# Recommendation scoring with gathered embeddings, attention weights and a three-layer MLP

A Trainium2 kernel in Tile, and a series of changes to it. Each change is traced through the code, then its result is given.

The kernel walks 1104 pairs of chunks, 512 samples of one field each. For every chunk `fetch` brings four blocks of 128 embedding rows, transposes them on PE and writes the columns to rotating `uTs` and `quTs` entries; `hidden` and `attend` read them in later steps, and `gate` and `top1` work on what those leave. Most blocks come by indirect DMA on the GpSimd queue, but slot 3 of selected chunks is copied row by row from the SP and Activation queues into `ring`. Tile orders the pooled tiles by their reads and writes. For `ring`, the landing of rows is counted by hand: 128 copies add 16 each to a semaphore and PE waits for the running total, while a buffer's refill is held behind the transposes that read it.

## The inputs

The reference program's inputs, by name, type and shape:

~~~text
r_batch_user: int32 [16384, 69]
r_batch_label: int32 [16384, 1]
L0_rec_emb: float32 [100001, 96]
L0_rec_W1: float32 [384, 64]
L0_rec_b1: float32 [64]
L0_rec_a1: float32 [64]
L0_rec_W2: float32 [64, 16]
L0_rec_b2: float32 [16]
L0_rec_W3: float32 [16, 1]
L0_rec_b3: float32 [1]
L0_rec_Wf1: float32 [1056, 200]
L0_rec_bf1: float32 [200]
L0_rec_af1: float32 [200]
L0_rec_Wf2: float32 [200, 80]
L0_rec_bf2: float32 [80]
L0_rec_af2: float32 [80]
L0_rec_Wf3: float32 [80, 1]
L0_rec_bf3: float32 [1]
L0_rec_window: float32 [10, 69]
~~~

## The kernel

This version passes the check below.

~~~python
from contextlib import ExitStack
import numpy as np
import concourse.bass as bass
import concourse.tile as tile
from concourse import mybir
from concourse._compat import with_exitstack
from concourse.masks import make_identity
F32 = mybir.dt.float32
I32 = mybir.dt.int32
U8 = mybir.dt.uint8
AF = mybir.ActivationFunctionType
ALU = mybir.AluOpType
PSUM = bass.MemoryType.PSUM
P = 128
B, F, E, G = 16384, 69, 96, 10
ITEM_NUM = 100000
H1, H2 = 64, 16
D1, D2 = 200, 80
DH = D1 // 2
BLK = 512
NBLK = B // BLK
NQ = BLK // P
NT = F * NQ
NCOL = NT + NQ
NPAIR = NBLK * F // 2
S_DICE = float(1.0 / np.sqrt(1.0 + 1e-9))
S_BN = float(1.0 / np.sqrt(1.0 + 1e-5))
NIDS = 4
NUT, NQUT = 12, 8
CLOSE = 9
HALVES = slice(0, BLK // 2), slice(BLK // 2, BLK)
NV = 4
PER_BANK = 512 // F
ROW_BYTES = 4 * E
SLOT = 3
SP_STEPS = 5.5
SP_FIRST = 8
SP_AHEAD = 14
SP_CHUNKS = [2 * (int(SP_STEPS * s) + SP_FIRST) + 1 for s in range(199)]
SP_RING = 6
ACT_ROWS = 20
ACT_FIRST = 4
ACT_GROUP = 3
ACT_AHEAD = 5
ACT_CHUNKS = [2 * ((s + 1) * P // ACT_ROWS + ACT_AHEAD) for s in range(170)]
ACT_RING = 6
SINGLES = SP_CHUNKS + ACT_CHUNKS
NSB = (len(SINGLES) + P - 1) // P
NSEM = 6
RING_BYTES = 4096
def chunk_of(c):
    return divmod(c, F)
class Pack:
    def __init__(self, **shapes):
        self.places, self.width = {}, 0
        for name, (row, n, m) in shapes.items():
            self.places[name] = slice(row, row + n), slice(self.width, self.width + m)
            self.width += m
    def of(self, tile, name):
        p, c = self.places[name]
        return tile[p, c]
    def fill(self, **values):
        t = np.zeros((P, self.width), np.float32)
        for name, v in values.items():
            p, c = self.places[name]
            t[p, c] = v
        return t
NEAR = Pack(
    W1=(0, E, 4 * H1),
    b1=(E, 1, H1),
    a1=(0, P, 1),
    W2T=(0, H2, 2 * H1),
    W3=(0, H2, 1),
    b2=(0, H2, 1),
    b3=(0, P, 1),
)
FAR = Pack(
    Wq=(0, E, D1),
    Wf2=(0, DH, 2 * D2),
    Wf3=(0, D2, 1),
    bf1=(0, DH, 2),
    af1=(0, DH, 2),
    bf2=(0, D2, 1),
    af2=(0, D2, 1),
    bf3=(0, P, 1),
)
FIELDS = Pack(
    Wg=(0, P, D1 // NV * E),
    window=(0, P, F),
)
@with_exitstack
def rec_kernel(
    ctx: ExitStack,
    tc: tile.TileContext,
    idx0: bass.AP,
    idx: bass.AP,
    emb: bass.AP,
    rows: bass.AP,
    single_rows: bass.AP,
    near: bass.AP,
    far: bass.AP,
    fields: bass.AP,
    out: bass.AP,
    ring: bass.AP,
):
    nc = tc.nc
    row_bytes = rows.bitcast(U8).rearrange("(o n) k -> o (n k)", o=1)
    const = ctx.enter_context(tc.tile_pool(name="const", bufs=1))
    ipool = ctx.enter_context(tc.tile_pool(name="ipool", bufs=2))
    upool = ctx.enter_context(tc.tile_pool(name="upool", bufs=12))
    ypool = ctx.enter_context(tc.tile_pool(name="ypool", bufs=4))
    ppool = ctx.enter_context(tc.tile_pool(name="ppool", bufs=6))
    bpool = ctx.enter_context(tc.tile_pool(name="bpool", bufs=2))
    xpool = ctx.enter_context(tc.tile_pool(name="xpool", bufs=1))
    ids = {0: const.tile([P, NCOL], I32, name="ids0")}
    nc.sync.dma_start(out=ids[0], in_=idx0)
    def load_ids(n):
        t = ipool.tile([P, NIDS, NCOL], I32, tag="ids", name=f"ids{n}")
        nc.sync.dma_start(out=t.rearrange("p b n -> p (b n)"), in_=idx[(n - 1) // NIDS])
        for k in range(NIDS):
            ids[n + k] = t[:, k, :]
    offsets = const.tile([P, NSB, P], I32, name="offsets")
    nc.sync.dma_start(out=offsets.rearrange("p b r -> p (b r)"), in_=single_rows)
    nc.vector.tensor_scalar(offsets, offsets, 3, None, ALU.mult)
    nc.vector.tensor_scalar(offsets, offsets, 7, None, ALU.logical_shift_left)
    wn = const.tile([P, NEAR.width], F32, name="wn")
    nc.sync.dma_start(out=wn, in_=near)
    wf = const.tile([P, FAR.width], F32, name="wf")
    nc.sync.dma_start(out=wf, in_=far)
    wv = const.tile([P, FIELDS.width], F32, name="wv")
    nc.sync.dma_start(out=wv, in_=fields)
    ident = const.tile([P, P], F32, name="ident")
    make_identity(nc, ident)
    w1 = NEAR.of(wn, "W1").rearrange("e (k h) -> e k h", h=H1)
    Cq = const.tile([E + 1, H1], F32, name="Cq")
    nc.vector.tensor_add(Cq[0:E, :], w1[:, 0, :], w1[:, 2, :])
    nc.vector.tensor_copy(Cq[E : E + 1], NEAR.of(wn, "b1"))
    AW = const.tile([P, H1], F32, name="AW")
    nc.vector.memset(AW[E:P, :], 0.0)
    nc.vector.tensor_copy(AW[E:P, 0 : H1 // 2], ident[E:P, E:P])
    nc.vector.tensor_sub(AW[0:E], w1[:, 1, :], w1[:, 2, :])
    BW = const.tile([P, H1], F32, name="BW")
    nc.vector.memset(BW[E:P, :], 0.0)
    nc.vector.tensor_copy(BW[E:P, H1 // 2 : H1], ident[E:P, E:P])
    nc.vector.tensor_copy(BW[0:E], w1[:, 3, :])
    uTs = [const.tile([P, BLK], F32, name=f"uT{i}") for i in range(NUT)]
    quTs = [const.tile([P, BLK], F32, name=f"quT{i}") for i in range(NQUT)]
    cT = const.tile([P, 2, BLK], F32, name="cT")
    qTs = []
    for i in range(2):
        t = const.tile([E + 1, BLK], F32, name=f"qT{i}")
        nc.vector.memset(t[E : E + 1, :], 1.0)
        qTs.append(t)
    a1c = NEAR.of(wn, "a1")
    na1c = const.tile([P, 1], F32, name="na1c")
    nc.vector.tensor_scalar(na1c, a1c, -1.0, 1.0, ALU.mult, ALU.add)
    w3 = NEAR.of(wn, "W3")
    w3b = const.tile([H2, E], F32, name="w3b")
    nc.vector.tensor_copy(w3b, w3.to_broadcast([H2, E]))
    b2m = const.tile([H2, P], F32, name="b2m")
    nc.vector.tensor_copy(b2m, NEAR.of(wn, "b2").to_broadcast([H2, P]))
    vrep = const.tile([P, E], F32, name="vrep")
    bb = const.tile([P, 1], F32, name="bb")
    wq = FAR.of(wf, "Wq")
    wf2 = FAR.of(wf, "Wf2").rearrange("e (k n) -> e k n", n=D2)
    wf3 = FAR.of(wf, "Wf3")
    bf1c = [FAR.of(wf, "bf1")[:, i : i + 1] for i in range(2)]
    af1c = [FAR.of(wf, "af1")[:, i : i + 1] for i in range(2)]
    bf2c = FAR.of(wf, "bf2")
    af2c = FAR.of(wf, "af2")
    bf3c = FAR.of(wf, "bf3")
    res = const.tile([P, NBLK * NQ], F32, name="res")
    def dice_weights(b, a, name):
        sb, sa, sna = (const.tile(list(b.shape), F32, name=f"{name}_{k}") for k in range(3))
        nc.vector.tensor_scalar_mul(sb, b, S_BN * S_DICE)
        nc.vector.tensor_scalar_mul(sa, a, S_BN)
        nc.vector.tensor_scalar(sna, a, -S_BN, S_BN, ALU.mult, ALU.add)
        return sb, sa, sna
    dice1 = [dice_weights(b, a, f"dice1_{i}") for i, (b, a) in enumerate(zip(bf1c, af1c))]
    dice2 = dice_weights(bf2c, af2c, "dice2")
    with tc.tile_pool(name="prep_ps", bufs=1, space=PSUM) as pps:
        pv = pps.tile([P, E], F32, name="pv")
        nc.tensor.matmul(pv, NEAR.of(wn, "W2T"), w3b, start=True, stop=True)
        nc.vector.tensor_copy(vrep, pv)
        pb = pps.tile([P, 1], F32, name="pb")
        nc.tensor.matmul(pb, b2m, w3, start=True, stop=True)
        nc.vector.tensor_add(bb, pb, NEAR.of(wn, "b3"))
    ps_tr = ctx.enter_context(tc.tile_pool(name="ps_tr", bufs=2, space=PSUM))
    ps_h = ctx.enter_context(tc.tile_pool(name="ps_h", bufs=2, space=PSUM))
    ps_x = ctx.enter_context(tc.tile_pool(name="ps_x", bufs=2, space=PSUM))
    ps_p = ctx.enter_context(tc.tile_pool(name="ps_p", bufs=1, space=PSUM))
    V = const.tile([E, F, D1], F32, name="V")
    wg = FIELDS.of(wv, "Wg").rearrange("p (n e) -> p n e", e=E)
    window = FIELDS.of(wv, "window")
    def field_weights(k):
        x, q = divmod(k, NV)
        x0, x1 = x * PER_BANK, min((x + 1) * PER_BANK, D1 // NV)
        pv = ps_x.tile([E, PER_BANK, F], F32, tag="x", name=f"pV{k}")[:, 0 : x1 - x0, :]
        at = slice(32 * q, 32 * q + G)
        for x in range(x0, x1):
            nc.tensor.matmul(pv[:, x - x0, :], wg[at, x, :], window[at], start=True, stop=True)
        copy = nc.scalar.copy if k % 2 else nc.vector.tensor_copy
        n = q * (D1 // NV)
        copy(V[:, :, n + x0 : n + x1], pv.rearrange("e n f -> e f n"))
    def gather(table, dst, index):
        nc.gpsimd.indirect_dma_start(
            out=dst,
            out_offset=None,
            in_=table,
            in_offset=bass.IndirectOffsetOnAxis(ap=index, axis=0),
        )
    def call(f, *args):
        return lambda: f(*args)
    places = {}
    class Singles:
        def __init__(self, name, engine, kind, chunks, first, buffers, group):
            self.name, self.engine, self.kind, self.group = name, engine, kind, group
            self.chunks, self.first, self.buffers = chunks, first, buffers
            self.sems = [tc.alloc_semaphore(f"{name}{k}") for k in range(NSEM)]
            self.given = [0] * NSEM
        def load(self, s, start):
            i, stop = self.first + s, min(P, start + self.group)
            _, values = nc.values_load_multi_w_load_instructions(
                offsets[i % P : i % P + 1, i // P, start:stop],
                engines=[self.kind],
                min_val=0,
                max_val=ITEM_NUM * ROW_BYTES,
                skip_runtime_bounds_check_because="offsets of rows of the table",
            )
            self.values = dict(enumerate(values, start))
        def fetch(self, s, start, stop):
            b, k = self.buffers[s % len(self.buffers)], s % NSEM
            for r in range(start, stop):
                if r % self.group == 0:
                    self.load(s, r)
                d = self.engine.dma_start(
                    out=ring[r : r + 1, b], in_=row_bytes[:, bass.ds(self.values[r], ROW_BYTES)]
                ).then_inc(self.sems[k], 16)
                tc.no_tile_sem_insts.add(d.ins.name)
                tc.declare_no_dep(d.ins, group=f"ring{b}", reason="a buffer's readers have waited for its rows")
                fresh.setdefault(b, []).append(d.ins)
            if stop == P:
                for ins in fresh.pop(b):
                    tc.add_to_no_dep_group(f"ring{b}", ins)
                self.given[k] += 16 * P
                places[self.chunks[s]] = b, self.sems[k], self.given[k]
    fresh = {}
    def single(c, t):
        return places.get(c) if t == SLOT else None
    def wait_for_single(c, t):
        if single(c, t):
            nc.tensor.wait_ge(*single(c, t)[1:])
    def read_rows(op, out, u, c, t, other, **how):
        at = single(c, t)
        ins = op(out, ring[:, at[0]].bitcast(F32) if at else u[:, 4 * (c % 2) + t, :], other, **how)
        if at:
            tc.declare_no_dep(ins.ins, group=f"ring{at[0]}", reason="waited for by semaphore")
    def head_gather(n):
        q = bpool.tile([P, NQ, E], F32, tag="q", name=f"q{n}")
        for k in range(NQ):
            gather(emb, q[:, k, :], ids[n][:, NT + k : NT + k + 1])
        return q
    def head_turn(n, q):
        pq = ps_x.tile([E, BLK], F32, tag="x", name=f"pq{n}")
        for k in range(NQ):
            nc.tensor.transpose(pq[:, k * P : (k + 1) * P], q[:, k, :], ident)
        nc.vector.tensor_copy(qTs[n % 2][0:E, 0:BLK], pq)
    def head_rows(n):
        for h in range(2):
            pc = ps_x.tile([P, BLK], F32, tag="x", name=f"pc{n}_{h}")
            nc.tensor.matmul(
                pc[E:P, :], Cq[:, h * H1 // 2 : (h + 1) * H1 // 2], qTs[n % 2], start=True, stop=True
            )
            nc.vector.tensor_copy(cT[E:P, h, :], pc[E:P])
    def label_rows(c):
        k = c % F
        places = [(uTs, NUT), (quTs, NQUT)]
        return [
            lambda t=t, h=h, m=m: nc.scalar.copy(t[c % m][E:P, :], cT[E:P, h, :])
            for h, (t, m) in enumerate(places)
            if k < m
        ]
    def fetch(i, between={}):
        u = upool.tile([P, 8, E], F32, tag="u", name=f"u{i}")
        for j in range(2):
            c = 2 * i + j
            n, k = chunk_of(c)
            ptr = ps_tr.tile([E, BLK], F32, tag="tr", name=f"ptr{c}")
            for t in range(NQ):
                for work in between.get((j, t), ()):
                    work()
                if single(c, t):
                    wait_for_single(c, t)
                else:
                    gather(rows, u[:, 4 * j + t, :], ids[n][:, 4 * k + t : 4 * k + t + 1])
                read_rows(nc.tensor.transpose, ptr[:, t * P : (t + 1) * P], u, c, t, ident)
            nc.vector.tensor_copy(uTs[c % NUT][0:E], ptr)
            nc.vector.tensor_tensor(quTs[c % NQUT][0:E], ptr, qTs[n % 2][0:E], ALU.mult)
    def hidden(i):
        ph = ps_h.tile([P, BLK], F32, tag="h", name=f"ph{i}")
        sums = [(2 * i + j, ph[j * H1 : (j + 1) * H1, :]) for j in range(2)]
        for c, p in sums:
            nc.tensor.matmul(p, AW, uTs[c % NUT], start=True, stop=False)
        for c, p in sums:
            nc.tensor.matmul(p, BW, quTs[c % NQUT], start=False, stop=True)
        y = ypool.tile([P, BLK], F32, tag="y", name=f"y{i}")
        nc.scalar.activation(y, ph, AF.Sigmoid, scale=S_DICE)
        phs[i], ys[i] = ph, y
    def gate(i):
        nc.scalar.activation(ys[i], ys[i], AF.Identity, bias=a1c, scale=na1c)
        nc.vector.tensor_mul(ys[i], phs.pop(i), ys[i])
    def attend(c):
        i, j = divmod(c, 2)
        pa = ps_x.tile([E, BLK], F32, tag="x", name=f"pa{c}")
        at = slice(j * H1, (j + 1) * H1)
        nc.tensor.matmul(pa, vrep[at], ys[i][at], start=True, stop=True)
        pres[c] = ppool.tile([E, BLK], F32, tag="pre", name=f"pre{c}")
        nc.vector.scalar_tensor_tensor(pres[c], pa, bb[0:E], uTs[c % NUT][0:E], ALU.add, ALU.mult)
    def top1(c):
        n, k = chunk_of(c)
        if k == 0:
            p1s[n] = [ps_p.tile([DH, BLK], F32, tag=f"p{h}", name=f"p1_{n}_{h}") for h in range(2)]
            for h, p in enumerate(p1s[n]):
                nc.tensor.matmul(p, wq[:, h * DH : (h + 1) * DH], qTs[n % 2][0:E], start=True, stop=False)
        pre = pres.pop(c)
        for h, p in enumerate(p1s[n]):
            nc.tensor.matmul(p, V[:, k, h * DH : (h + 1) * DH], pre, start=False, stop=(k == F - 1))
    def top1_last(n):
        for s in HALVES:
            for k in (F - 2, F - 1):
                for h, p in enumerate(p1s[n]):
                    weights = V[:, k, h * DH : (h + 1) * DH]
                    nc.tensor.matmul(p[:, s], weights, pres[n * F + k][:, s], start=False, stop=(k == F - 1 and s is HALVES[1]))
    def top1_gates(n):
        x1s[n] = xpool.tile([DH, 2, BLK], F32, tag="x1", name=f"x1_{n}")
        gs = [xpool.tile([DH, BLK], F32, tag=f"g{h}", name=f"g1_{n}_{h}") for h in range(2)]
        def first(h):
            nc.scalar.activation(gs[h], p1s[n][h], AF.Sigmoid, bias=dice1[h][0], scale=S_BN * S_DICE)
        def second(h):
            _, sa, sna = dice1[h]
            nc.scalar.activation(gs[h], gs[h], AF.Identity, bias=sa, scale=sna)
            nc.vector.scalar_tensor_tensor(x1s[n][:, h, :], p1s[n][h], bf1c[h], gs[h], ALU.add, ALU.mult)
        return [call(f, h) for f in (first, second) for h in range(2)]
    def top2(n):
        x2 = xpool.tile([D2, BLK], F32, tag="x2", name=f"x2_{n}")
        g2 = xpool.tile([DH, BLK], F32, tag="g0", name=f"g2_{n}")[0:D2]
        p2 = ps_x.tile([D2, BLK], F32, tag="x", name=f"p2_{n}")
        for i in range(2):
            nc.tensor.matmul(p2, wf2[:, i, :], x1s[n][:, i, :], start=(i == 0), stop=(i == 1))
        x2s[n] = x2
        sb, sa, sna = dice2
        def first():
            nc.scalar.activation(g2, p2, AF.Sigmoid, bias=sb, scale=S_BN * S_DICE)
        def second():
            nc.scalar.activation(g2, g2, AF.Identity, bias=sa, scale=sna)
            nc.vector.scalar_tensor_tensor(x2, p2, bf2c, g2, ALU.add, ALU.mult)
        return [first, second]
    def top3(n):
        x2 = x2s.pop(n)
        p3 = ps_x.tile([P, NQ], F32, tag="x", name=f"p3_{n}")
        for k in range(NQ):
            nc.tensor.matmul(p3[:, k : k + 1], x2[:, k * P : (k + 1) * P], wf3, start=True, stop=True)
        nc.vector.tensor_scalar(res[:, n * NQ : (n + 1) * NQ], p3, bf3c, None, ALU.add)
    def store(n0, n1):
        p4 = ps_x.tile([n1 - n0, P], F32, tag="x", name=f"p4_{n0}")
        nc.tensor.transpose(p4, res[:, n0:n1], ident)
        r = ypool.tile([P, BLK], F32, tag="y", name=f"r{n0}")[0 : n1 - n0, 0:P]
        nc.vector.tensor_copy(r, p4)
        nc.sync.dma_start(out=out[n0 * P : n1 * P].rearrange("(m p) o -> m (p o)", p=P), in_=r)
    def finish():
        n = NBLK - 1
        x1 = xpool.tile([DH, 2, BLK], F32, tag="x1", name="x1_last")
        g1 = [xpool.tile([DH, BLK], F32, tag=f"g{h}", name=f"g1_last_{h}") for h in range(2)]
        x2 = xpool.tile([D2, BLK], F32, tag="x2", name="x2_last")
        g2 = ypool.tile([P, BLK], F32, tag="y", name="g2_last")[0:D2]
        r = ypool.tile([P, BLK], F32, tag="y", name="r_last")[0:1]
        p2 = [ps_x.tile([D2, BLK // 2], F32, tag="x", name=f"p2_last_{k}") for k in range(2)]
        p3 = [ps_h.tile([1, BLK // 2], F32, tag="h", name=f"p3_last_{k}") for k in range(2)]
        sb, sa, sna = dice2
        for s in HALVES:
            for h in range(2):
                nc.scalar.activation(
                    g1[h][:, s], p1s[n][h][:, s], AF.Sigmoid, bias=dice1[h][0], scale=S_BN * S_DICE
                )
            nc.scalar.activation(g1[0][:, s], g1[0][:, s], AF.Identity, bias=dice1[0][1], scale=dice1[0][2])
            nc.vector.tensor_scalar(g1[1][:, s], g1[1][:, s], dice1[1][2], dice1[1][1], ALU.mult, ALU.add)
            for h in (1, 0):
                nc.vector.scalar_tensor_tensor(
                    x1[:, h, s], p1s[n][h][:, s], bf1c[h], g1[h][:, s], ALU.add, ALU.mult
                )
        for s, p in zip(HALVES, p2):
            for h in (1, 0):
                nc.tensor.matmul(p, wf2[:, h, :], x1[:, h, s], start=(h == 1), stop=(h == 0))
            nc.scalar.activation(g2[:, s], p, AF.Sigmoid, bias=sb, scale=S_BN * S_DICE)
            nc.vector.tensor_scalar(g2[:, s], g2[:, s], sna, sa, ALU.mult, ALU.add)
            nc.vector.scalar_tensor_tensor(x2[:, s], p, bf2c, g2[:, s], ALU.add, ALU.mult)
        for s, p in zip(HALVES, p3):
            nc.tensor.matmul(p, wf3, x2[:, s], start=True, stop=True)
            nc.vector.tensor_scalar(r[:, s], p, bf3c[0:1], None, ALU.add)
        nc.sync.dma_start(out=out[n * BLK :].rearrange("p o -> o p"), in_=r)
    pres, p1s, x1s, x2s, qs, phs, ys = ({} for _ in range(7))
    plan = {}
    def at(step, *work):
        plan.setdefault(step, []).extend(work)
    by_sync = Singles("sp", nc.sync, mybir.EngineType.SP, SP_CHUNKS, 0, range(SP_RING), 32)
    for s, m in enumerate(SP_CHUNKS):
        at(max(0, m // 2 - SP_AHEAD), lambda s=s: by_sync.fetch(s, 0, P))
    by_scalar = Singles(
        "act",
        nc.scalar,
        mybir.EngineType.Activation,
        ACT_CHUNKS,
        len(SP_CHUNKS),
        range(SP_RING, SP_RING + ACT_RING),
        32,
    )
    def scalar_rows(i, first, last):
        row, stop = (min(i * ACT_ROWS + n, len(ACT_CHUNKS) * P) for n in (first, last))
        while row < stop:
            s, start = divmod(row, P)
            n = min(P - start, stop - row)
            by_scalar.fetch(s, start, start + n)
            row += n
    c = NPAIR - CLOSE
    last = NPAIR - 1
    gates, tops2, tops3 = {}, {}, {}
    late = []
    def tops(step, chunks):
        for m in chunks:
            at(step, call(top1, m))
            n, k = chunk_of(m)
            if k == F - 1:
                gates[step], tops2[step + 1], tops3[step + 2] = n, n, n
    def busy(i):
        jobs = []
        if i in gates:
            jobs += top1_gates(gates[i])
        if i in tops2:
            jobs += top2(tops2[i])
        if i in tops3:
            top3(tops3[i])
        for m in (2 * i - 2, 2 * i - 1):
            if m >= F:
                jobs += label_rows(m)
        rows = [(r, min(r + ACT_GROUP, ACT_ROWS)) for r in range(ACT_FIRST if i >= 2 else 0, ACT_ROWS, ACT_GROUP)]
        while rows or jobs:
            if rows and i < c:
                scalar_rows(i, *rows.pop(0))
            else:
                rows = []
            if jobs:
                jobs.pop(0)()
    for i in range(c):
        if i >= 3:
            at(i, call(gate, i - 3))
        if i >= 4:
            at(i, call(attend, 2 * i - 8), call(attend, 2 * i - 7))
        if i >= 2:
            at(i, call(scalar_rows, i, 0, ACT_FIRST), call(hidden, i - 2))
        if i >= 5:
            due = late + [2 * i - 10, 2 * i - 9]
            late = [due.pop()] if due[-1] % F == 0 else []
            tops(i, due)
        at(i, call(busy, i), call(fetch, i))
    def hide(k):
        hidden(k)
        gate(k)
    def attends(k):
        attend(2 * k)
        attend(2 * k + 1)
    def both(k):
        return [2 * k, 2 * k + 1]
    at(c, call(gate, c - 3), call(attends, c - 4), call(hide, c - 2))
    tops(c, late + both(c - 5))
    at(c, call(attends, c - 3))
    tops(c, both(c - 4))
    at(c, call(fetch, c, {(1, 0): [call(hide, c - 1)]}))
    at(c + 1, call(attends, c - 2))
    tops(c + 1, both(c - 3))
    at(c + 1, call(attends, c - 1))
    tops(c + 1, both(c - 2))
    at(c + 1, call(fetch, c + 1, {(1, 0): [call(hide, c)]}))
    for i in range(c + 2, c + 5):
        tops(i, both(i - 3))
        at(i, call(attends, i - 2), call(fetch, i, {(1, 0): [call(hide, i - 1)]}))
    i = c + 5
    tops(i, both(i - 3))
    at(i, call(attends, i - 2))
    for i in range(c + 5, NPAIR):
        between = {
            (0, 1): [call(hide, i - 1)],
            (0, 2): [call(top1, 2 * i - 4)],
            (1, 0): [call(top1, 2 * i - 3)],
            (1, 2): [call(attends, i - 1)],
        }
        at(i, call(fetch, i, between))
    at(last, call(store, 0, (NBLK - 1) * NQ))
    at(NPAIR, call(top1, 2 * last - 2), call(hide, last), call(top1, 2 * last - 1))
    at(NPAIR, call(attends, last), call(top1_last, NBLK - 1), finish)
    for n in range(NBLK):
        first = n * F // 2
        if n > 0:
            if n % NIDS == 1:
                at(max(0, first - 50), call(load_ids, n))
            at(first - 14, lambda n=n: qs.__setitem__(n, head_gather(n)))
            at(first - 11, lambda n=n: head_turn(n, qs.pop(n)))
            at(first - 9, call(head_rows, n))
    for k in range(NV * ((D1 // NV + PER_BANK - 1) // PER_BANK)):
        at(k // 8, call(field_weights, k))
    with tc.manual_schedule():
        qs[0] = head_gather(0)
        head_turn(0, qs.pop(0))
        head_rows(0)
        for m in range(NUT):
            for job in label_rows(m):
                job()
        for i in range(NPAIR + 1):
            for work in plan.pop(i, []):
                work()
    assert not plan
def kernel(**inputs):
    import concourse.bacc as bacc
    from concourse.bass_utils import run_bass_kernel_spmd
    x = {k.removeprefix("L0_rec_").removeprefix("r_"): np.asarray(v) for k, v in inputs.items()}
    user = x["batch_user"].reshape(NBLK, NQ, P, F).transpose(0, 2, 3, 1).reshape(NBLK, P, NT)
    labels = x["batch_label"].reshape(NBLK, NQ, P).transpose(0, 2, 1)
    ids = np.concatenate([user, labels], axis=2)
    groups = np.concatenate([ids[1:], ids[:1]], axis=0).reshape(-1, NIDS, P, NCOL)
    def side_by_side(a, n):
        return a.reshape(n, -1, a.shape[1]).transpose(1, 0, 2).reshape(-1, n * a.shape[1])
    singles = np.zeros((P, NSB, P), np.int32)
    for s, m in enumerate(SINGLES):
        n, k = chunk_of(m)
        singles[s % P, s // P] = ids[n][:, 4 * k + SLOT]
    wg, wv = np.zeros((NV, 32, D1 // NV, E), np.float32), np.zeros((NV, 32, F), np.float32)
    wg[:, :G] = x["Wf1"][: G * E].reshape(G, E, NV, D1 // NV).transpose(2, 0, 3, 1)
    wv[:, :G] = x["window"]
    arrays = {
        "idx0": ids[0],
        "idx": groups.transpose(0, 2, 1, 3).reshape(-1, P, NIDS * NCOL),
        "emb": x["emb"],
        "rows": np.concatenate([x["emb"][:ITEM_NUM], np.zeros((1, E), np.float32)], axis=0),
        "single_rows": singles.reshape(P, -1),
        "near": NEAR.fill(
            W1=side_by_side(x["W1"], 4),
            b1=x["b1"],
            a1=np.tile(x["a1"], 2)[:, None],
            W2T=np.tile(x["W2"].T, 2),
            W3=x["W3"],
            b2=x["b2"][:, None],
            b3=x["b3"],
        ),
        "far": FAR.fill(
            Wq=x["Wf1"][G * E :],
            Wf2=side_by_side(x["Wf2"], 2),
            Wf3=x["Wf3"],
            bf1=x["bf1"].reshape(2, DH).T,
            af1=x["af1"].reshape(2, DH).T,
            bf2=x["bf2"][:, None],
            af2=x["af2"][:, None],
            bf3=x["bf3"],
        ),
        "fields": FIELDS.fill(Wg=wg.reshape(P, -1), window=wv.reshape(P, F)),
    }
    arrays = {f"in_{k}": np.ascontiguousarray(v) for k, v in arrays.items()}
    nc = bacc.Bacc("TRN2", target_bir_lowering=False, num_devices=1, dynamic_dma_scratch_size=RING_BYTES)
    args = [
        nc.dram_tensor(k, v.shape, mybir.dt.from_np(v.dtype), kind="ExternalInput").ap() for k, v in arrays.items()
    ]
    out = nc.dram_tensor("out_0", (B, 1), F32, kind="ExternalOutput").ap()
    ring = nc.alloc_sbuf_tensor("ring", [P, SP_RING + ACT_RING, ROW_BYTES], U8).ap()
    with tile.TileContext(nc) as tc:
        rec_kernel(tc, *args, out, ring)
    r = run_bass_kernel_spmd(nc, [arrays], core_ids=[0])
    return r.results[0]["out_0"]
~~~

## The check

Each version is built for the chip and then run in the instruction-level simulator with its race detector on. The run must end, and the outputs must be finite and agree with the reference within bounds. A version can fail by a data race (a PSUM bank conflict among them), a semaphore race, a deadlock, NaN or inf, wrong values, a read of memory that it has not written, or a refusal by the build. The simulator fills memory that was never written with NaN and refuses most reads of bytes that still belong to an earlier tile. Tile gives a tile its slot at its first write; tiles of one tag take their slots in the order in which the code first writes them, while other ready work may be reordered; a deadlock over slots is found when the kernel is built.

## Change 1, to the kernel above

~~~diff
--- before.py
+++ after.py
@@ -26,27 +26,27 @@
 S_DICE = float(1.0 / np.sqrt(1.0 + 1e-9))
 S_BN = float(1.0 / np.sqrt(1.0 + 1e-5))
 NIDS = 4
-NUT, NQUT = 12, 8
+NUT, NQUT = 8, 6
 CLOSE = 9
 HALVES = slice(0, BLK // 2), slice(BLK // 2, BLK)
 NV = 4
 PER_BANK = 512 // F
 ROW_BYTES = 4 * E
 SLOT = 3
-SP_STEPS = 5.5
+SP_STEPS = 8.5
 SP_FIRST = 8
-SP_AHEAD = 14
-SP_CHUNKS = [2 * (int(SP_STEPS * s) + SP_FIRST) + 1 for s in range(199)]
+SP_AHEAD = 16
+SP_CHUNKS = [2 * (int(SP_STEPS * s) + SP_FIRST) + 1 for s in range(128)]
 SP_RING = 6
-ACT_ROWS = 20
+ACT_ROWS = 8
 ACT_FIRST = 4
 ACT_GROUP = 3
 ACT_AHEAD = 5
-ACT_CHUNKS = [2 * ((s + 1) * P // ACT_ROWS + ACT_AHEAD) for s in range(170)]
-ACT_RING = 6
+ACT_CHUNKS = [2 * ((s + 1) * P // ACT_ROWS + ACT_AHEAD) for s in range(0)]
+ACT_RING = 1
 SINGLES = SP_CHUNKS + ACT_CHUNKS
 NSB = (len(SINGLES) + P - 1) // P
-NSEM = 6
+NSEM = 4
 RING_BYTES = 4096
 def chunk_of(c):
     return divmod(c, F)
@@ -107,8 +107,8 @@
     row_bytes = rows.bitcast(U8).rearrange("(o n) k -> o (n k)", o=1)
     const = ctx.enter_context(tc.tile_pool(name="const", bufs=1))
     ipool = ctx.enter_context(tc.tile_pool(name="ipool", bufs=2))
-    upool = ctx.enter_context(tc.tile_pool(name="upool", bufs=12))
-    ypool = ctx.enter_context(tc.tile_pool(name="ypool", bufs=4))
+    upool = ctx.enter_context(tc.tile_pool(name="upool", bufs=19))
+    ypool = ctx.enter_context(tc.tile_pool(name="ypool", bufs=3))
     ppool = ctx.enter_context(tc.tile_pool(name="ppool", bufs=6))
     bpool = ctx.enter_context(tc.tile_pool(name="bpool", bufs=2))
     xpool = ctx.enter_context(tc.tile_pool(name="xpool", bufs=1))
@@ -451,14 +451,14 @@
             if jobs:
                 jobs.pop(0)()
     for i in range(c):
+        if i >= 2:
+            at(i, call(hidden, i - 2), call(scalar_rows, i, 0, ACT_FIRST))
         if i >= 3:
-            at(i, call(gate, i - 3))
+            at(i, call(attend, 2 * i - 6), call(attend, 2 * i - 5))
+        if i >= 2:
+            at(i, call(gate, i - 2))
         if i >= 4:
-            at(i, call(attend, 2 * i - 8), call(attend, 2 * i - 7))
-        if i >= 2:
-            at(i, call(scalar_rows, i, 0, ACT_FIRST), call(hidden, i - 2))
-        if i >= 5:
-            due = late + [2 * i - 10, 2 * i - 9]
+            due = late + [2 * i - 8, 2 * i - 7]
             late = [due.pop()] if due[-1] % F == 0 else []
             tops(i, due)
         at(i, call(busy, i), call(fetch, i))
@@ -470,10 +470,8 @@
         attend(2 * k + 1)
     def both(k):
         return [2 * k, 2 * k + 1]
-    at(c, call(gate, c - 3), call(attends, c - 4), call(hide, c - 2))
-    tops(c, late + both(c - 5))
-    at(c, call(attends, c - 3))
-    tops(c, both(c - 4))
+    at(c, call(hide, c - 2), call(attends, c - 3))
+    tops(c, late + both(c - 4))
     at(c, call(fetch, c, {(1, 0): [call(hide, c - 1)]}))
     at(c + 1, call(attends, c - 2))
     tops(c + 1, both(c - 3))
~~~

The change shortens the uTs, quTs, NSEM and ypool rotations, deepens upool, fetches single rows on the sync queue alone, and issues gate, attend and top1 earlier in the main loop. Two things are to be checked: whether each uTs entry is read by attend before fetch rewrites it, and whether no two sync fetches that can be in flight together share one of the four semaphores.

`uTs` has 8 entries, so `fetch` of pair i rewrites the two that pair i-4 filled. In the main loop `call(attend, 2 * i - 6), call(attend, 2 * i - 5)` read pair i-3 ahead of step i's `fetch`, so pair i-4 was read in step i-1. In the tail `call(attends, c - 3)` stands before `fetch(c + 1)`. Tile orders each rewrite after those reads, so the entries hold.

`b, k = self.buffers[s % len(self.buffers)], s % NSEM` now pairs six buffers with four semaphores. Fetch 0 (chunk 17, read in pair 8) and fetch 4 (chunk 85) both count on `sems[0]`, but fill buffers 0 and 4. On PE's side a fetch is held by the transposes that read its own buffer, and buffer 4 is new. SP can issue fetch 4 while PE still stands at its wait for 128 × 16 = 2048.

Rows of fetch 4 can then fill the count in place of rows of fetch 0, as the Trainium skill (DMA: Bandwidth & Descriptors) describes for DMAs sharing a semaphore. That is a semaphore race.

Verdict: it fails with a semaphore race.

Result: the version failed with a semaphore race.

~~~text
SemaphoreRace: SP (I-3622) increments semaphore 100:sp0 from 2048 to 2064 and is not ordered after PE (I-1737)'s wait for it >= 2048, which can be met by SP (I-279) (incremented it to 16), SP (I-280) (incremented it to 32), SP (I-281) (incremented it to 48), SP (I-282) (incremented it to 64), SP (I-283) (incremented it to 80), SP (I-284) (incremented it to 96), SP (I-285) (incremented it to 112), SP (I-286) (incremented it to 128), SP (I-287) (incremented it to 144), SP (I-288) (incremented it to 160), SP (I-289) (incremented it to 176), SP (I-290) (incremented it to 192), SP (I-291) (incremented it to 208), SP (I-292) (incremented it to 224), SP (I-293) (incremented it to 240), SP (I-294) (incremented it to 256), SP (I-295) (incremented it to 272), SP (I-296) (incremented it to 288), SP (I-297) (incremented it to 304), SP (I-298) (incremented it to 320), SP (I-299) (incremented it to 336), SP (I-300) (incremented it to 352), SP (I-301) (incremented it to 368), SP (I-302) (incremented it to 384), SP (I-303) (incremented it to 400), SP (I-304) (incremented it to 416), SP (I-305) (incremented it to 432), SP (I-306) (incremented it to 448), SP (I-307) (incremented it to 464), SP (I-308) (incremented it to 480), SP (I-309) (incremented it to 496), SP (I-310) (incremented it to 512),  [cut]
~~~

## Change 2, to the kernel above

~~~diff
--- before.py
+++ after.py
@@ -26,27 +26,27 @@
 S_DICE = float(1.0 / np.sqrt(1.0 + 1e-9))
 S_BN = float(1.0 / np.sqrt(1.0 + 1e-5))
 NIDS = 4
-NUT, NQUT = 12, 8
+NUT, NQUT = 8, 6
 CLOSE = 9
 HALVES = slice(0, BLK // 2), slice(BLK // 2, BLK)
 NV = 4
 PER_BANK = 512 // F
 ROW_BYTES = 4 * E
 SLOT = 3
-SP_STEPS = 5.5
+SP_STEPS = 17
 SP_FIRST = 8
-SP_AHEAD = 14
-SP_CHUNKS = [2 * (int(SP_STEPS * s) + SP_FIRST) + 1 for s in range(199)]
-SP_RING = 6
-ACT_ROWS = 20
+SP_AHEAD = 24
+SP_CHUNKS = [2 * (int(SP_STEPS * s) + SP_FIRST) + 1 for s in range(64)]
+SP_RING = 4
+ACT_ROWS = 8
 ACT_FIRST = 4
 ACT_GROUP = 3
 ACT_AHEAD = 5
-ACT_CHUNKS = [2 * ((s + 1) * P // ACT_ROWS + ACT_AHEAD) for s in range(170)]
-ACT_RING = 6
+ACT_CHUNKS = [2 * ((s + 1) * P // ACT_ROWS + ACT_AHEAD) for s in range(68)]
+ACT_RING = 4
 SINGLES = SP_CHUNKS + ACT_CHUNKS
 NSB = (len(SINGLES) + P - 1) // P
-NSEM = 6
+NSEM = 4
 RING_BYTES = 4096
 def chunk_of(c):
     return divmod(c, F)
@@ -107,8 +107,8 @@
     row_bytes = rows.bitcast(U8).rearrange("(o n) k -> o (n k)", o=1)
     const = ctx.enter_context(tc.tile_pool(name="const", bufs=1))
     ipool = ctx.enter_context(tc.tile_pool(name="ipool", bufs=2))
-    upool = ctx.enter_context(tc.tile_pool(name="upool", bufs=12))
-    ypool = ctx.enter_context(tc.tile_pool(name="ypool", bufs=4))
+    upool = ctx.enter_context(tc.tile_pool(name="upool", bufs=19))
+    ypool = ctx.enter_context(tc.tile_pool(name="ypool", bufs=3))
     ppool = ctx.enter_context(tc.tile_pool(name="ppool", bufs=6))
     bpool = ctx.enter_context(tc.tile_pool(name="bpool", bufs=2))
     xpool = ctx.enter_context(tc.tile_pool(name="xpool", bufs=1))
@@ -451,14 +451,14 @@
             if jobs:
                 jobs.pop(0)()
     for i in range(c):
+        if i >= 2:
+            at(i, call(hidden, i - 2), call(scalar_rows, i, 0, ACT_FIRST))
         if i >= 3:
-            at(i, call(gate, i - 3))
+            at(i, call(attend, 2 * i - 6), call(attend, 2 * i - 5))
+        if i >= 2:
+            at(i, call(gate, i - 2))
         if i >= 4:
-            at(i, call(attend, 2 * i - 8), call(attend, 2 * i - 7))
-        if i >= 2:
-            at(i, call(scalar_rows, i, 0, ACT_FIRST), call(hidden, i - 2))
-        if i >= 5:
-            due = late + [2 * i - 10, 2 * i - 9]
+            due = late + [2 * i - 8, 2 * i - 7]
             late = [due.pop()] if due[-1] % F == 0 else []
             tops(i, due)
         at(i, call(busy, i), call(fetch, i))
@@ -470,10 +470,8 @@
         attend(2 * k + 1)
     def both(k):
         return [2 * k, 2 * k + 1]
-    at(c, call(gate, c - 3), call(attends, c - 4), call(hide, c - 2))
-    tops(c, late + both(c - 5))
-    at(c, call(attends, c - 3))
-    tops(c, both(c - 4))
+    at(c, call(hide, c - 2), call(attends, c - 3))
+    tops(c, late + both(c - 4))
     at(c, call(fetch, c, {(1, 0): [call(hide, c - 1)]}))
     at(c + 1, call(attends, c - 2))
     tops(c + 1, both(c - 3))
@@ -488,8 +486,8 @@
     at(i, call(attends, i - 2))
     for i in range(c + 5, NPAIR):
         between = {
-            (0, 1): [call(hide, i - 1)],
-            (0, 2): [call(top1, 2 * i - 4)],
+            (0, 2): [call(hide, i - 1)],
+            (0, 3): [call(top1, 2 * i - 4)],
             (1, 0): [call(top1, 2 * i - 3)],
             (1, 2): [call(attends, i - 1)],
         }
~~~

The change thins the single-row fetches on both queues, sets both rings and NSEM to four, resizes the uTs, quTs, upool and ypool rotations, and reorders the main loop and tail. Two things are to be checked: whether a semaphore's next fetch waits until its previous chunk has been read, and whether hidden and attend read each quTs and uTs entry before fetch rewrites it.

`SP_RING`, `ACT_RING` and `NSEM` are all 4, so `s % len(self.buffers)` and `s % NSEM` advance together: fetch s+4 of a queue uses the buffer and the semaphore of fetch s. PE waits for the total in `given`, 2048 more per use, and only then transposes the whole buffer. On SP, fetch s is read in pair 17s+8 and fetch s+4 stands in step 17s+52; on the scalar queue the steps are 16s+21 and 16s+64. Each refill therefore follows that transpose in the code and overwrites bytes it read, so it waits for it. No increment of the next round can precede the wait, and the semaphores hold.

`fetch` of pair i rewrites the `quTs` entries of pair i-3 and the `uTs` entries of pair i-4. Step i issues `hidden` for pair i-2 and `attend` for pair i-3 ahead of `fetch`, so both readers came one step earlier. In the tail, `hide` for pair i-1 runs inside `fetch` of pair i, and `attends` has read pair c-3 before `fetch(c)` and pair i-2 before each later `fetch`, sooner still. Both rotations hold.

Verdict: it passes the check.

Result: the version passed the check.

## Change 3, to the kernel above

~~~diff
--- before.py
+++ after.py
@@ -26,27 +26,27 @@
 S_DICE = float(1.0 / np.sqrt(1.0 + 1e-9))
 S_BN = float(1.0 / np.sqrt(1.0 + 1e-5))
 NIDS = 4
-NUT, NQUT = 12, 8
+NUT, NQUT = 8, 6
 CLOSE = 9
 HALVES = slice(0, BLK // 2), slice(BLK // 2, BLK)
 NV = 4
 PER_BANK = 512 // F
 ROW_BYTES = 4 * E
 SLOT = 3
-SP_STEPS = 5.5
+SP_STEPS = 8.5
 SP_FIRST = 8
-SP_AHEAD = 14
-SP_CHUNKS = [2 * (int(SP_STEPS * s) + SP_FIRST) + 1 for s in range(199)]
+SP_AHEAD = 16
+SP_CHUNKS = [2 * (int(SP_STEPS * s) + SP_FIRST) + 1 for s in range(128)]
 SP_RING = 6
-ACT_ROWS = 20
+ACT_ROWS = 8
 ACT_FIRST = 4
 ACT_GROUP = 3
 ACT_AHEAD = 5
-ACT_CHUNKS = [2 * ((s + 1) * P // ACT_ROWS + ACT_AHEAD) for s in range(170)]
-ACT_RING = 6
+ACT_CHUNKS = [2 * ((s + 1) * P // ACT_ROWS + ACT_AHEAD) for s in range(68)]
+ACT_RING = 4
 SINGLES = SP_CHUNKS + ACT_CHUNKS
 NSB = (len(SINGLES) + P - 1) // P
-NSEM = 6
+NSEM = 4
 RING_BYTES = 4096
 def chunk_of(c):
     return divmod(c, F)
@@ -107,7 +107,7 @@
     row_bytes = rows.bitcast(U8).rearrange("(o n) k -> o (n k)", o=1)
     const = ctx.enter_context(tc.tile_pool(name="const", bufs=1))
     ipool = ctx.enter_context(tc.tile_pool(name="ipool", bufs=2))
-    upool = ctx.enter_context(tc.tile_pool(name="upool", bufs=12))
+    upool = ctx.enter_context(tc.tile_pool(name="upool", bufs=14))
     ypool = ctx.enter_context(tc.tile_pool(name="ypool", bufs=4))
     ppool = ctx.enter_context(tc.tile_pool(name="ppool", bufs=6))
     bpool = ctx.enter_context(tc.tile_pool(name="bpool", bufs=2))
@@ -280,15 +280,15 @@
             for h, (t, m) in enumerate(places)
             if k < m
         ]
-    def fetch(i, between={}):
+    def fetch(i, between=None):
         u = upool.tile([P, 8, E], F32, tag="u", name=f"u{i}")
         for j in range(2):
+            if j == 1 and between:
+                between()
             c = 2 * i + j
             n, k = chunk_of(c)
             ptr = ps_tr.tile([E, BLK], F32, tag="tr", name=f"ptr{c}")
             for t in range(NQ):
-                for work in between.get((j, t), ()):
-                    work()
                 if single(c, t):
                     wait_for_single(c, t)
                 else:
@@ -367,36 +367,12 @@
         r = ypool.tile([P, BLK], F32, tag="y", name=f"r{n0}")[0 : n1 - n0, 0:P]
         nc.vector.tensor_copy(r, p4)
         nc.sync.dma_start(out=out[n0 * P : n1 * P].rearrange("(m p) o -> m (p o)", p=P), in_=r)
-    def finish():
-        n = NBLK - 1
-        x1 = xpool.tile([DH, 2, BLK], F32, tag="x1", name="x1_last")
-        g1 = [xpool.tile([DH, BLK], F32, tag=f"g{h}", name=f"g1_last_{h}") for h in range(2)]
-        x2 = xpool.tile([D2, BLK], F32, tag="x2", name="x2_last")
-        g2 = ypool.tile([P, BLK], F32, tag="y", name="g2_last")[0:D2]
+    def top3_last(n):
+        x2 = x2s.pop(n)
+        p3 = ps_x.tile([1, BLK], F32, tag="x", name="p3_last")
+        nc.tensor.matmul(p3, wf3, x2, start=True, stop=True)
         r = ypool.tile([P, BLK], F32, tag="y", name="r_last")[0:1]
-        p2 = [ps_x.tile([D2, BLK // 2], F32, tag="x", name=f"p2_last_{k}") for k in range(2)]
-        p3 = [ps_h.tile([1, BLK // 2], F32, tag="h", name=f"p3_last_{k}") for k in range(2)]
-        sb, sa, sna = dice2
-        for s in HALVES:
-            for h in range(2):
-                nc.scalar.activation(
-                    g1[h][:, s], p1s[n][h][:, s], AF.Sigmoid, bias=dice1[h][0], scale=S_BN * S_DICE
-                )
-            nc.scalar.activation(g1[0][:, s], g1[0][:, s], AF.Identity, bias=dice1[0][1], scale=dice1[0][2])
-            nc.vector.tensor_scalar(g1[1][:, s], g1[1][:, s], dice1[1][2], dice1[1][1], ALU.mult, ALU.add)
-            for h in (1, 0):
-                nc.vector.scalar_tensor_tensor(
-                    x1[:, h, s], p1s[n][h][:, s], bf1c[h], g1[h][:, s], ALU.add, ALU.mult
-                )
-        for s, p in zip(HALVES, p2):
-            for h in (1, 0):
-                nc.tensor.matmul(p, wf2[:, h, :], x1[:, h, s], start=(h == 1), stop=(h == 0))
-            nc.scalar.activation(g2[:, s], p, AF.Sigmoid, bias=sb, scale=S_BN * S_DICE)
-            nc.vector.tensor_scalar(g2[:, s], g2[:, s], sna, sa, ALU.mult, ALU.add)
-            nc.vector.scalar_tensor_tensor(x2[:, s], p, bf2c, g2[:, s], ALU.add, ALU.mult)
-        for s, p in zip(HALVES, p3):
-            nc.tensor.matmul(p, wf3, x2[:, s], start=True, stop=True)
-            nc.vector.tensor_scalar(r[:, s], p, bf3c[0:1], None, ALU.add)
+        nc.vector.tensor_scalar(r, p3, bf3c[0:1], None, ALU.add)
         nc.sync.dma_start(out=out[n * BLK :].rearrange("p o -> o p"), in_=r)
     pres, p1s, x1s, x2s, qs, phs, ys = ({} for _ in range(7))
     plan = {}
@@ -474,29 +450,29 @@
     tops(c, late + both(c - 5))
     at(c, call(attends, c - 3))
     tops(c, both(c - 4))
-    at(c, call(fetch, c, {(1, 0): [call(hide, c - 1)]}))
+    at(c, call(fetch, c, call(hide, c - 1)))
     at(c + 1, call(attends, c - 2))
     tops(c + 1, both(c - 3))
     at(c + 1, call(attends, c - 1))
     tops(c + 1, both(c - 2))
-    at(c + 1, call(fetch, c + 1, {(1, 0): [call(hide, c)]}))
-    for i in range(c + 2, c + 5):
+    at(c + 1, call(fetch, c + 1, call(hide, c)))
+    for i in range(c + 2, NPAIR):
         tops(i, both(i - 3))
-        at(i, call(attends, i - 2), call(fetch, i, {(1, 0): [call(hide, i - 1)]}))
-    i = c + 5
+        at(i, call(attends, i - 2), call(fetch, i, call(hide, i - 1)))
+    i = NPAIR
     tops(i, both(i - 3))
-    at(i, call(attends, i - 2))
-    for i in range(c + 5, NPAIR):
-        between = {
-            (0, 1): [call(hide, i - 1)],
-            (0, 2): [call(top1, 2 * i - 4)],
-            (1, 0): [call(top1, 2 * i - 3)],
-            (1, 2): [call(attends, i - 1)],
-        }
-        at(i, call(fetch, i, between))
-    at(last, call(store, 0, (NBLK - 1) * NQ))
-    at(NPAIR, call(top1, 2 * last - 2), call(hide, last), call(top1, 2 * last - 1))
-    at(NPAIR, call(attends, last), call(top1_last, NBLK - 1), finish)
+    at(i, call(hide, last), call(attends, i - 2))
+    tops(i, both(i - 2))
+    at(i, call(store, 0, (NBLK - 1) * NQ), call(attends, last))
+    tops(i, both(last))
+    def finish():
+        n = NBLK - 1
+        for job in top1_gates(n):
+            job()
+        for job in top2(n):
+            job()
+        top3_last(n)
+    at(i, finish)
     for n in range(NBLK):
         first = n * F // 2
         if n > 0:
~~~

The change thins the single-row fetches, sets NSEM to four under an SP_RING of six, shrinks uTs and quTs, deepens upool, and replaces the split tail with a uniform one. Two things are to be checked: whether attend reads each of the eight uTs entries before fetch rewrites it, and whether each semaphore count reached proves that the awaited chunk's own rows have landed.

With eight `uTs` entries, `fetch` of pair i rewrites those of pair i-4. The main loop keeps `call(attend, 2 * i - 8), call(attend, 2 * i - 7)`, which read exactly pair i-4, and plans them in step i ahead of `call(fetch, i)`. In step c `call(attends, c - 4)` and `call(attends, c - 3)` both precede `fetch`. Every rewrite follows its read in the code and Tile keeps that order, so the eight entries hold.

The sync fetches use `s % NSEM` with four semaphores and `s % len(self.buffers)` with six buffers. Fetch 0 is chunk 17, fetch 4 is chunk 85; both count on `sems[0]`, in buffers 0 and 4. PE waits in pair 8 for 2048, which is 128 rows at 16. Fetch 4 goes to a buffer no transpose has read, so no reader delays it, and the first fetch tied to a read of buffer 0 is fetch 6.

SP may therefore add chunk 85's increments before PE's wait is met. The total of 2048 then proves nothing about which rows landed, and the wait races with those increments.

Verdict: it fails with a semaphore race.

Result: the version failed with a semaphore race.

~~~text
SemaphoreRace: SP (I-4269) increments semaphore 100:sp0 from 2048 to 2064 and is not ordered after PE (I-1990)'s wait for it >= 2048, which can be met by SP (I-279) (incremented it to 16), SP (I-280) (incremented it to 32), SP (I-281) (incremented it to 48), SP (I-282) (incremented it to 64), SP (I-283) (incremented it to 80), SP (I-284) (incremented it to 96), SP (I-285) (incremented it to 112), SP (I-286) (incremented it to 128), SP (I-287) (incremented it to 144), SP (I-288) (incremented it to 160), SP (I-289) (incremented it to 176), SP (I-290) (incremented it to 192), SP (I-291) (incremented it to 208), SP (I-292) (incremented it to 224), SP (I-293) (incremented it to 240), SP (I-294) (incremented it to 256), SP (I-295) (incremented it to 272), SP (I-296) (incremented it to 288), SP (I-297) (incremented it to 304), SP (I-298) (incremented it to 320), SP (I-299) (incremented it to 336), SP (I-300) (incremented it to 352), SP (I-301) (incremented it to 368), SP (I-302) (incremented it to 384), SP (I-303) (incremented it to 400), SP (I-304) (incremented it to 416), SP (I-305) (incremented it to 432), SP (I-306) (incremented it to 448), SP (I-307) (incremented it to 464), SP (I-308) (incremented it to 480), SP (I-309) (incremented it to 496), SP (I-310) (incremented it to 512),  [cut]
~~~

## Change 4, on top of change 2

~~~diff
--- before.py
+++ after.py
@@ -26,9 +26,8 @@
 S_DICE = float(1.0 / np.sqrt(1.0 + 1e-9))
 S_BN = float(1.0 / np.sqrt(1.0 + 1e-5))
 NIDS = 4
-NUT, NQUT = 8, 6
-CLOSE = 9
-HALVES = slice(0, BLK // 2), slice(BLK // 2, BLK)
+NUT, NQUT = 12, 8
+CLOSE = 6
 NV = 4
 PER_BANK = 512 // F
 ROW_BYTES = 4 * E
@@ -280,15 +279,15 @@
             for h, (t, m) in enumerate(places)
             if k < m
         ]
-    def fetch(i, between={}):
+    def fetch(i, between=None):
         u = upool.tile([P, 8, E], F32, tag="u", name=f"u{i}")
         for j in range(2):
+            if j == 1 and between:
+                between()
             c = 2 * i + j
             n, k = chunk_of(c)
             ptr = ps_tr.tile([E, BLK], F32, tag="tr", name=f"ptr{c}")
             for t in range(NQ):
-                for work in between.get((j, t), ()):
-                    work()
                 if single(c, t):
                     wait_for_single(c, t)
                 else:
@@ -325,12 +324,6 @@
         pre = pres.pop(c)
         for h, p in enumerate(p1s[n]):
             nc.tensor.matmul(p, V[:, k, h * DH : (h + 1) * DH], pre, start=False, stop=(k == F - 1))
-    def top1_last(n):
-        for s in HALVES:
-            for k in (F - 2, F - 1):
-                for h, p in enumerate(p1s[n]):
-                    weights = V[:, k, h * DH : (h + 1) * DH]
-                    nc.tensor.matmul(p[:, s], weights, pres[n * F + k][:, s], start=False, stop=(k == F - 1 and s is HALVES[1]))
     def top1_gates(n):
         x1s[n] = xpool.tile([DH, 2, BLK], F32, tag="x1", name=f"x1_{n}")
         gs = [xpool.tile([DH, BLK], F32, tag=f"g{h}", name=f"g1_{n}_{h}") for h in range(2)]
@@ -367,36 +360,12 @@
         r = ypool.tile([P, BLK], F32, tag="y", name=f"r{n0}")[0 : n1 - n0, 0:P]
         nc.vector.tensor_copy(r, p4)
         nc.sync.dma_start(out=out[n0 * P : n1 * P].rearrange("(m p) o -> m (p o)", p=P), in_=r)
-    def finish():
-        n = NBLK - 1
-        x1 = xpool.tile([DH, 2, BLK], F32, tag="x1", name="x1_last")
-        g1 = [xpool.tile([DH, BLK], F32, tag=f"g{h}", name=f"g1_last_{h}") for h in range(2)]
-        x2 = xpool.tile([D2, BLK], F32, tag="x2", name="x2_last")
-        g2 = ypool.tile([P, BLK], F32, tag="y", name="g2_last")[0:D2]
+    def top3_last(n):
+        x2 = x2s.pop(n)
+        p3 = ps_x.tile([1, BLK], F32, tag="x", name="p3_last")
+        nc.tensor.matmul(p3, wf3, x2, start=True, stop=True)
         r = ypool.tile([P, BLK], F32, tag="y", name="r_last")[0:1]
-        p2 = [ps_x.tile([D2, BLK // 2], F32, tag="x", name=f"p2_last_{k}") for k in range(2)]
-        p3 = [ps_h.tile([1, BLK // 2], F32, tag="h", name=f"p3_last_{k}") for k in range(2)]
-        sb, sa, sna = dice2
-        for s in HALVES:
-            for h in range(2):
-                nc.scalar.activation(
-                    g1[h][:, s], p1s[n][h][:, s], AF.Sigmoid, bias=dice1[h][0], scale=S_BN * S_DICE
-                )
-            nc.scalar.activation(g1[0][:, s], g1[0][:, s], AF.Identity, bias=dice1[0][1], scale=dice1[0][2])
-            nc.vector.tensor_scalar(g1[1][:, s], g1[1][:, s], dice1[1][2], dice1[1][1], ALU.mult, ALU.add)
-            for h in (1, 0):
-                nc.vector.scalar_tensor_tensor(
-                    x1[:, h, s], p1s[n][h][:, s], bf1c[h], g1[h][:, s], ALU.add, ALU.mult
-                )
-        for s, p in zip(HALVES, p2):
-            for h in (1, 0):
-                nc.tensor.matmul(p, wf2[:, h, :], x1[:, h, s], start=(h == 1), stop=(h == 0))
-            nc.scalar.activation(g2[:, s], p, AF.Sigmoid, bias=sb, scale=S_BN * S_DICE)
-            nc.vector.tensor_scalar(g2[:, s], g2[:, s], sna, sa, ALU.mult, ALU.add)
-            nc.vector.scalar_tensor_tensor(x2[:, s], p, bf2c, g2[:, s], ALU.add, ALU.mult)
-        for s, p in zip(HALVES, p3):
-            nc.tensor.matmul(p, wf3, x2[:, s], start=True, stop=True)
-            nc.vector.tensor_scalar(r[:, s], p, bf3c[0:1], None, ALU.add)
+        nc.vector.tensor_scalar(r, p3, bf3c[0:1], None, ALU.add)
         nc.sync.dma_start(out=out[n * BLK :].rearrange("p o -> o p"), in_=r)
     pres, p1s, x1s, x2s, qs, phs, ys = ({} for _ in range(7))
     plan = {}
@@ -451,14 +420,14 @@
             if jobs:
                 jobs.pop(0)()
     for i in range(c):
+        if i >= 3:
+            at(i, call(gate, i - 3))
+        if i >= 4:
+            at(i, call(attend, 2 * i - 8), call(attend, 2 * i - 7))
         if i >= 2:
-            at(i, call(hidden, i - 2), call(scalar_rows, i, 0, ACT_FIRST))
-        if i >= 3:
-            at(i, call(attend, 2 * i - 6), call(attend, 2 * i - 5))
-        if i >= 2:
-            at(i, call(gate, i - 2))
-        if i >= 4:
-            due = late + [2 * i - 8, 2 * i - 7]
+            at(i, call(scalar_rows, i, 0, ACT_FIRST), call(hidden, i - 2))
+        if i >= 5:
+            due = late + [2 * i - 10, 2 * i - 9]
             late = [due.pop()] if due[-1] % F == 0 else []
             tops(i, due)
         at(i, call(busy, i), call(fetch, i))
@@ -470,31 +439,33 @@
         attend(2 * k + 1)
     def both(k):
         return [2 * k, 2 * k + 1]
-    at(c, call(hide, c - 2), call(attends, c - 3))
-    tops(c, late + both(c - 4))
-    at(c, call(fetch, c, {(1, 0): [call(hide, c - 1)]}))
+    at(c, call(gate, c - 3), call(attends, c - 4), call(hide, c - 2))
+    tops(c, late + both(c - 5))
+    at(c, call(attends, c - 3))
+    tops(c, both(c - 4))
+    at(c, call(fetch, c, call(hide, c - 1)))
     at(c + 1, call(attends, c - 2))
     tops(c + 1, both(c - 3))
     at(c + 1, call(attends, c - 1))
     tops(c + 1, both(c - 2))
-    at(c + 1, call(fetch, c + 1, {(1, 0): [call(hide, c)]}))
-    for i in range(c + 2, c + 5):
+    at(c + 1, call(fetch, c + 1, call(hide, c)))
+    for i in range(c + 2, NPAIR):
         tops(i, both(i - 3))
-        at(i, call(attends, i - 2), call(fetch, i, {(1, 0): [call(hide, i - 1)]}))
-    i = c + 5
+        at(i, call(attends, i - 2), call(fetch, i, call(hide, i - 1)))
+    i = NPAIR
     tops(i, both(i - 3))
-    at(i, call(attends, i - 2))
-    for i in range(c + 5, NPAIR):
-        between = {
-            (0, 2): [call(hide, i - 1)],
-            (0, 3): [call(top1, 2 * i - 4)],
-            (1, 0): [call(top1, 2 * i - 3)],
-            (1, 2): [call(attends, i - 1)],
-        }
-        at(i, call(fetch, i, between))
-    at(last, call(store, 0, (NBLK - 1) * NQ))
-    at(NPAIR, call(top1, 2 * last - 2), call(hide, last), call(top1, 2 * last - 1))
-    at(NPAIR, call(attends, last), call(top1_last, NBLK - 1), finish)
+    at(i, call(hide, last), call(attends, i - 2))
+    tops(i, both(i - 2))
+    at(i, call(store, 0, (NBLK - 1) * NQ), call(attends, last))
+    tops(i, both(last))
+    def finish():
+        n = NBLK - 1
+        for job in top1_gates(n):
+            job()
+        for job in top2(n):
+            job()
+        top3_last(n)
+    at(i, finish)
     for n in range(NBLK):
         first = n * F // 2
         if n > 0:
~~~

The change restores twelve uTs and eight quTs, keeps upool at 19 and ypool at three, returns the main loop to its later gate and attend order, and simplifies the tail. Two things are to be checked: whether all pools, the ring and the DMA scratch fit together in an SBUF partition, and whether three ypool slots cover every y live between hidden and attend.

Per partition, `uTs` takes 12 × 2048 = 24576 bytes and `quTs` 8 × 2048 = 16384, which is 12288 more than in the version it starts from. With `V` at 55200, `wv` at 19488 and the smaller tiles, each padded to 32 bytes, `const` comes to 132704. `ipool` adds 8960, `upool` 19 × 3072 = 58368, `ypool` 6144, `ppool` 12288, `bpool` 3072 and the eight ring buffers 3072: 224608 in all. The Trainium skill (SBUF — State Buffer) gives 224 KiB, or 229376 bytes, so 4768 remain before the DMA scratch of `RING_BYTES` is taken. `xpool`, opened last, needs `x1` 4096 plus 2048 each for `g0`, `g1` and `x2`, which is 10240. It does not fit.

In step i `attend` finishes pair i-4 before `hidden` writes the y of pair i-2, so at most two earlier y tiles are live there. The tail's `hide` and `attends` also keep at most two, and `r` takes the third slot. Three slots suffice. The partition's size decides: the build refuses the kernel at `xpool`.

Verdict: the build refuses it.

Result: the version was refused by the build.

~~~text
ValueError: Not enough space for pool "xpool" with 10 kb per partition, max_allocated=0 in MemoryType.SB. There was 0.5 kb per partition left
  Pool allocated at kernel.py:113
  line 542, in kernel: rec_kernel(tc, *args, out, ring)
~~~
